# A change to a kernel

A Trainium2 kernel in raw Bass. Each change is traced through the code before it is run; then its result is given, and at the end why.

## The inputs

The reference program's inputs, by name, type and shape:

~~~text
x: float32 [8, 256, 256]
ctx_1024: float32 [8, 256, 256]
mask_BxS2_if1: int32 [8, 256]
mask_Bx1xS2_ik0: int32 [8, 1, 256]
g_xattn: float32 [4]
g_ffn: float32 [4]
L0_xattn_Wq: float32 [256, 256]
L0_xattn_Wk: float32 [256, 256]
L0_xattn_Wv: float32 [256, 256]
L0_xattn_Wcq: float32 [256, 256]
L0_xattn_Wck: float32 [256, 256]
L0_xattn_Wcv: float32 [256, 256]
L0_xattn_gamma: float32 [256]
L0_xattn_beta: float32 [256]
L0_xattn_W1: float32 [256, 256]
L0_xattn_b1: float32 [256]
L0_ffn_router_W: float32 [256, 15]
L0_ffn_router_b: float32 [15]
L0_ffn_sW1: float32 [256, 256]
L0_ffn_sb1: float32 [256]
L0_ffn_sW2: float32 [256, 256]
L0_ffn_sb2: float32 [256]
L0_ffn_eW1: float32 [15, 256, 256]
L0_ffn_eb1: float32 [15, 256]
L0_ffn_eW2: float32 [15, 256, 256]
L0_ffn_eb2: float32 [15, 256]
L1_xattn_Wq: float32 [256, 256]
L1_xattn_bq: float32 [256]
L1_xattn_Wk: float32 [256, 256]
L1_xattn_bk: float32 [256]
L1_xattn_Wv: float32 [256, 256]
L1_xattn_bv: float32 [256]
L1_xattn_Wo: float32 [256, 256]
L1_xattn_bo: float32 [256]
L1_ffn_gate_w: float32 [8, 256]
L1_ffn_expert_gate: float32 [8, 704, 256]
L1_ffn_expert_up: float32 [8, 704, 256]
L1_ffn_expert_down: float32 [8, 256, 704]
L1_ffn_shared_gate: float32 [704, 256]
L1_ffn_shared_up: float32 [704, 256]
L1_ffn_shared_down: float32 [256, 704]
L2_xattn_Wq: float32 [256, 256]
L2_xattn_bq: float32 [256]
L2_xattn_Wk: float32 [256, 256]
L2_xattn_bk: float32 [256]
L2_xattn_Wv: float32 [256, 256]
L2_xattn_bv: float32 [256]
L2_xattn_Wo: float32 [256, 256]
L2_xattn_bo: float32 [256]
L2_ffn_ln_gamma: float32 [256]
L2_ffn_ln_beta: float32 [256]
L2_ffn_Wr: float32 [8, 256]
L2_ffn_W12: float32 [8, 2048, 256]
L2_ffn_W3: float32 [8, 256, 1024]
L3_xattn_ln_gamma: float32 [256]
L3_xattn_ln_beta: float32 [256]
L3_xattn_w_q: float32 [256, 1024]
L3_xattn_w_kv: float32 [256, 2048]
L3_xattn_w_out: float32 [1024, 256]
L3_xattn_b_out: float32 [256]
L3_xattn_gate: float32 [1]
L3_ffn_shared_up: float32 [1, 256, 1024]
L3_ffn_shared_down: float32 [1, 1024, 256]
L3_ffn_routed_up: float32 [8, 256, 1024]
L3_ffn_routed_down: float32 [8, 1024, 256]
L3_ffn_router_w: float32 [256, 8]
~~~

## The kernel

This version passes the check below. Parts that the changes do not touch are left out, as marked.

~~~python
from contextlib import ExitStack
import numpy as np
import concourse.bass as bass
from concourse import mybir
from concourse.alu_op_type import AluOpType as ALU
F32 = mybir.dt.float32
F32R = mybir.dt.float32r
BF16 = mybir.dt.bfloat16
I32 = mybir.dt.int32
ACT = mybir.ActivationFunctionType
AX = mybir.AxisListType
P = 128
B = 8
S = 256
D = 256
N = B * S
T = N // P
KC = D // P
TB = S // P
BS = 128
XROWS = 64 * BS
BIG = 3.0e38
# ... lines 23 to 58 left out
        v.tensor_scalar(dst[:, t, :], src[:, t, :], st["mv"][:, t, 0:1], st["rstd"][:, t:t + 1],
                        ALU.subtract, ALU.mult)
# ... lines 61 to 65 left out
class Alloc:
# ... lines 67 to 77 left out
    def sem(self, name):
        self.sems.append(self.nc.alloc_semaphore(f"{self.name}_{name}"))
        return self.sems[-1]
def result_rows(E, K):
    return (N * K + E * (BS - 1)) // BS * BS
def moe_phase(nc, G, name, layer, E, K, FC, CG, R, NS, NRAW, EARLY, PER, glu, func, shared, w_dram, rw_dram, rb_dram=None,
# ... lines 84 to 97 left out
    UW = (2 if glu else 1) * HC
    CW = KC * UW + CG * D
# ... lines 100 to 105 left out
    NGA = 4 if LATE and glu else 8
# ... lines 107 to 118 left out
    x, ident = G["x"], G["ident"]
    tg = G["tanh_g"][:, 4 + layer:5 + layer]
    with ExitStack() as ctx:
        M = Alloc(nc, ctx, name)
        sb, ps, sem = M.sb, M.ps, M.sem
# ... lines 124 to 127 left out
        p_k, slot_r = G["p_k"], G["slot_r"]
# ... lines 129 to 139 left out
        bn, mv = (early("bn", [P, T, 6]), early("mv", [P, T, 2])) if layer == 0 else (None, G["mv"])
# ... lines 141 to 143 left out
        nT = [early(f"nT{q}", [P, KC, P]) for q in range(2)]
# ... lines 145 to 176 left out
        if LATE:
            gath = [sb(f"gath{q}", [P, K, D]) for q in range(NGA)]
        else:
            gath = [whi[:, :, :].rearrange("p r c -> p (r c)")[:, K * D * q:K * D * (q + 1)].bitcast(F32).rearrange("p (k d) -> p k d", k=K)
# ... lines 181 to 187 left out
        loaded, var_ready, rstd_ready, stats, n_ready, nt_turned, nT_ready, lg_ready = (sem(s) for s in (
# ... lines 189 to 221 left out
        def up_cols(g, k):
            at = g * CW + k * UW
            return slice(at, at + UW)
        def down_cols(g, c):
            at = g * CW + KC * UW + c * D
# ... lines 227 to 232 left out
        with nc.Block() as block:
# ... lines 234 to 280 left out
            def _(pool):
                def split_piece(u):
                    src, hi_, lo_ = pieces[u]
                    cols = raw[u % NRAW][:, 0:src.shape[1]]
# ... lines 285 to 314 left out
                if LATE:
                    at, q = loads[-1]
# ... lines 317 to 567 left out
            def _(v):
                def bc_e(a):
                    return a[:, :].rearrange("p (t o) -> p t o", o=1).broadcast_to([P, T, E])
                def moments(g):
                    if layer == 0:
                        for t in range(8 * g, 8 * g + 8):
                            v.bn_stats(bn[:, t, :], x[:, t, :])
                        v.drain()
                        for t in range(8 * g, 8 * g + 8):
                            v.bn_aggr(mv[:, t, :], bn[:, t, :])
                        v.drain()
                    r8 = slice(8 * g, 8 * g + 8)
                    v.tensor_scalar(tmp[:, r8], mv[:, r8, 1], 1e-5, None, ALU.add).then_inc(var_ready, 1)
# ... lines 581 to 929 left out
def setup_phase(nc, G, I):
    with ExitStack() as ctx:
        A = Alloc(nc, ctx, "set")
        loaded = A.sem("loaded")
        before = A.sb("before", [P, P])
# ... lines 935 to 956 left out
    G = {
        "x": A.sb("x", [P, T, D]),
        "ident": A.sb("ident", [P, P]),
        "identr": A.sb("identr", [P, P], F32R),
        "before_bf": A.sb("before_bf", [P, P], BF16),
        "ones_bf": A.sb("ones_bf", [P, P], BF16),
# ... lines 963 to 967 left out
        "p_k": [A.sb(f"p_{k}", [P, T]) for k in range(3)],
        "slot_r": A.sb("slot_r", [P, T, 3], I32),
        "tanh_g": A.sb("tanh_g", [P, 8]),
        "mv": A.sb("mv", [P, T, 2]),
# ... lines 972 to 977 left out
def moe_layer(nc, G, I, layer, jobs=(), out=None):
# ... lines 979 to 1033 left out
def load_split(nc, name, jobs, st_cols, loads=None, vector_first=None, scalar_first=None, pool_work=None):
    with ExitStack() as ctx:
        A = Alloc(nc, ctx, name)
# ... lines 1037 to 1080 left out
def wide_phase(nc, G, I, name, layer, K, rows, weights, w, inner, gate):
# ... lines 1082 to 1095 left out
    with ExitStack() as ctx:
        A = Alloc(nc, ctx, name)
        sb, ps, sem = A.sb, A.ps, A.sem
        hl = lambda n, shape: [sb(f"{n}_{h}", shape, F32R) for h in ("hi", "lo")]
        x, ident = G["x"], G["ident"]
        wq, wk, wv, wo = (w[n] for n in ("q", "k", "v", "o"))
        seen = sb("seen", [P, TB])
        tg, bo, gb, gate_sb = sb("tg", [P, 1]), sb("bo", [P, D]), sb("gb", [P, 2, D]), sb("gate", [P, 1])
        bn, mv = sb("bn", [P, T, 6]), sb("mv", [P, T, 2])
        root, root2, var, minus_half = (sb(n, [P, T]) for n in ("root", "root2", "var", "minus_half"))
        gath = sb("gath", [P, TB, K, D])
        QT, KT = hl("QT", [P, H, S]), hl("KT", [P, 8, S])
        V = hl("V", [P, TB, HD])
        n_sb = sb("n", [P, TB, D])
        nT, cT = hl("nT", [P, KC, S]), hl("cT", [P, KC, S])
# ... lines 1111 to 1118 left out
        loaded, tg_ready, cleared, c_in = (sem(n) for n in ("loaded", "tg_ready", "cleared", "c_in"))
        rows_in, rows_used, mv_ready, root_ready, biased, bo_ready = (
            sem(n) for n in ("rows_in", "rows_used", "mv_ready", "root_ready", "biased", "bo_ready"))
        s_ready, m_ready, e_done, r_done, n_done, t_ready, ph_done, pl_done, pv_done, oh_done, ol_done, out_ready = (
            sem(n) for n in ("s_ready", "m_ready", "e_done", "r_done", "n_done", "t_ready", "ph_done", "pl_done", "pv_done",
                             "oh_done", "ol_done", "out_ready"))
        n_ready, rd_ready, rd_hi, rd_done = (sem(n) for n in ("n_ready", "rd_ready", "rd_hi", "rd_done"))
        CUTS = [1, B - 1]
        PIECES = [*range(K), "stats", "means"]
        TAKE = dict(zip((*range(10 - 2 * (K - 1), 12, 2), 12, 13), PIECES))
# ... lines 1129 to 1141 left out
        def bc_t(a, n):
            return a.rearrange("p (o n) -> p o n", o=1).broadcast_to([P, TB, n])
        with nc.Block() as block:
            @block.sync
            def _(sp):
                def load_c(i, lo, nxt):
                    b = i + nxt
                    srcs = [G["ctxT"][h][b] if isinstance(b, int) else
                            G["ctxT"][h][bass.ds(sp.snap(b), 1)].rearrange("o p k s -> (o p) k s") for h in range(2)]
                    if not (isinstance(i, int) and i + nxt == 0):
                        wait_own(sp, rd_ready, i, lo, nxt - 1, "V1", 1, False)
                    for h in range(2):
                        sp.dma_start(cT[h][:, :, :].bitcast(F32), srcs[h]).then_inc(c_in, 16)
# ... lines 1155 to 1256 left out
            def _(act):
# ... lines 1258 to 1276 left out
                def round_(i, lo, turn, a, pos, kind, part):
                    bank = r_ps[pos % 2]
                    both = bank[:, :].rearrange("p (c s) -> p c s", c=2)
# ... lines 1280 to 1320 left out
            def _(v):
                def take_rows(b, piece):
                    tiles = range(TB * b, TB * b + TB)
                    if piece == 0:
                        v.wait_ge(rows_in, 16 * TB * K * (b + 1))
                    v.drain()
                    if piece == "stats":
                        for t in tiles:
                            ins = v.bn_stats(bn[:, t, :], x[:, t, :])
                    elif piece == "means":
                        for t in tiles:
                            ins = v.bn_aggr(mv[:, t, :], bn[:, t, :])
                        ins.then_inc(mv_ready, 1)
                    else:
                        for t in tiles:
                            ins = v.scalar_tensor_tensor(x[:, t, :], gath[:, t % TB, piece, :], G["p_k"][piece][:, t:t + 1], x[:, t, :], ALU.mult, ALU.add)
                        if piece == K - 1:
                            ins.then_inc(rows_used, 1)
# ... lines 1339 to 1363 left out
                def moments(b):
                    tiles = range(TB * b, TB * b + TB)
                    v.drain()
                    for t in tiles:
                        v.bn_stats(bn[:, t, :], x[:, t, :])
                    v.drain()
                    for t in tiles:
                        v.bn_aggr(G["mv"][:, t, :], bn[:, t, :])
                def residual(b, t, src):
                    if t == 0:
                        v.wait_ge(biased, b + 1)
                    xt = x[:, TB * b + t, :]
                    return v.scalar_tensor_tensor(xt, src, tg[:, 0:1], xt, ALU.mult, ALU.add)
                def round_(i, lo, a, pos, kind, part):
                    bank = r_ps[pos % 2]
                    both = bank[:, :].rearrange("p (c s) -> p c s", c=2)
# ... lines 1380 to 1385 left out
                    elif kind == "nT":
                        v.tensor_tensor(nT[1][:, part, :], bank[:, 0:S], nT[0][:, part, :].bitcast(F32), ALU.subtract).then_inc(rd_done, 1)
# ... lines 1388 to 1393 left out
                    elif kind == "kT":
                        v.tensor_tensor(KT[1][:, 2 * part:2 * part + 2, :], both, KT[0][:, 2 * part:2 * part + 2, :].bitcast(F32), ALU.subtract).then_inc(rd_done, 1)
                    else:
                        half = 512 * (kind == "V1")
                        v.tensor_tensor(V[1][:, part, half:half + 512], bank[:, :], V[0][:, part, half:half + 512].bitcast(F32), ALU.subtract).then_inc(rd_done, 1)
# ... lines 1399 to 1412 left out
                v.tensor_scalar(bo[:, :], bo[:, :], tg[:, :], None, ALU.mult).then_inc(bo_ready, 1)
# ... lines 1414 to 1443 left out
            def _(pool):
                def normalize(s):
                    pool.wait_ge(r_done, s + 1)
                    pool.tensor_tensor(p_sb[s % 4][:, :, :], p_sb[s % 4][:, :, :],
                                       ri[:, s % 4, :].rearrange("p (t o) -> p t o", o=1).broadcast_to([P, TB, S]), ALU.mult).then_inc(n_done, 1)
                def fetch(b, t):
                    if b > 0 and t == 0:
                        pool.wait_ge(rows_used, b)
                    for k in range(K):
                        pool.indirect_dma_start(out=gath[:, t, k, :], out_offset=None, in_=G["rows_y"][0:rows, :],
                                                in_offset=bass.IndirectOffsetOnAxis(ap=G["slot_r"][:, TB * b + t, k:k + 1], axis=0)
                                                ).then_inc(rows_in, 16)
                def roots(b, half):
                    r2 = slice(TB * b, TB * b + TB)
                    if half == 0:
                        pool.wait_ge(mv_ready, b + 1)
# ... lines 1460 to 1474 left out
                def norm(b, piece):
                    if piece == 0 and b == 1:
                        pool.wait_ge(rd_ready, FIRST.index(("nT", 1)) + 1)
                    elif piece == 0:
                        pool.wait_ge(rd_ready, PRO + (b - 2) * NRD + [r[1:] for r in BODY].index(("nT", 1)) + 1)
                    if piece < TB:
                        at = TB * b + piece
                        pool.tensor_scalar(n_sb[:, piece, :], x[:, at, :], mv[:, at, 0:1], root2[:, at:at + 1], ALU.subtract, ALU.mult)
                        pool.drain()
                    elif piece == TB:
                        pool.tensor_tensor(n_sb[:, :, :], n_sb[:, :, :], bc_t(gb[:, 0, :], D), ALU.mult)
                        pool.drain()
                    else:
                        pool.tensor_tensor(n_sb[:, :, :], n_sb[:, :, :], bc_t(gb[:, 1, :], D), ALU.add).then_inc(n_ready, 1)
                def add_bias(b):
                    pool.tensor_tensor(x_of(b), x_of(b), bc_t(bo[:, :], D), ALU.add).then_inc(biased, 1)
# ... lines 1491 to 1495 left out
                pool.drain().then_inc(cleared, 1)
# ... lines 1497 to 1502 left out
                pool.wait_ge(bo_ready, 1)
                for s in range(LEAD - 1):
                    normalize(s)
                for i in range(B):
                    for h in range(H):
# ... lines 1508 to 1512 left out
                        if i == 0 and h in (1, 2):
                            norm(1, 2 * h - 2)
                            norm(1, 2 * h - 1)
# ... lines 1516 to 1520 left out
                        if 0 < i < B - 1 and h in (0, 1):
                            norm(i + 1, 2 * h)
                            norm(i + 1, 2 * h + 1)
                        if h == 10:
                            add_bias(i)
def small_phase(nc, G, I, name, layer, K, rows, weights, w, mask, biases, rotary):
    H, dh, L = 16, 16, 8
    NS = B * H
    scale = 0.25
    NEG = -1.0e9 if rotary else -BIG
    QB = 384 if rotary else 512
    MC = 3 if rotary else 2
# ... lines 1533 to 1556 stand in the diff
        return 2 * b + 1 + ((kind == "k") == (b > 0))
    with ExitStack() as ctx:
        A = Alloc(nc, ctx, name)
        sb, ps, sem = A.sb, A.ps, A.sem
        hl = lambda n, shape: [sb(f"{n}_{h}", shape, F32R) for h in ("hi", "lo")]
        x, ident, identr = G["x"], G["ident"], G["identr"]
        wq, wk, wv, wo = (w[n] for n in ("q", "k", "v", "o"))
# ... lines 1564 to 1570 stand in the diff
        if rotary:
            cs = sb("cs", [P, TB, 3, 8])
            tri_f, tri, ident16 = sb("tri_f", [P, P]), sb("tri", [P, 2, P], BF16), sb("ident16", [P, P], BF16)
            bad, ok16, kq = sb("bad", [P, B, TB]), sb("ok16", [P, B, TB], BF16), sb("kq", [P, B, TB])
            dg, dgc = sb("dg", [P, B, TB, P], BF16), sb("dgc", [P, B, P], BF16)
            ind = sb("ind", [P, B, P])
            r1, r2, r3, r4 = (sb(f"turn{q}", [P, TB, D]) for q in range(4))
        n_sb = sb("n", [P, TB, D])
        nT, cT = hl("nT", [P, KC, S]), hl("cT", [P, KC, S])
        qf, kf = sb("qf", [P, TB, D]), sb("kf", [P, TB, D])
        qs, ks = (sb(n, [P, TB, H, 4, dh], F32R) for n in ("qs", "ks"))
        QT = [sb(f"QT{q}", [P, 2, H // 2, S], F32R) for q in range(2)]
        KT = [sb(f"KT{q}", [P, H // 2, S], F32R) for q in range(2)]
# ... lines 1584 to 1588 left out
        ri = sb("ri", [P, 16])
        o_sb = sb("o", [P, TB, D])
        OT = hl("OT", [P, 2, S])
        s_ps = [ps(f"s{q}", [P, 512]) for q in range(2)]
        t_ps = [ps(f"t{q}", [P, 512]) for q in range(2)]
        o_ps = [ps(f"o{q}", [P, 512]) for q in range(2)]
# ... lines 1595 to 1607 stand in the diff
            return bank[:, :].rearrange("p (c s) -> p c s", c=2)
        def rotate(e, b, kind, a1, a2):
            f = qf if kind == "q" else kf
            half = lambda y, i: y[:, :, :].rearrange("p t (h e d) -> p t h e d", e=2, d=8)[:, :, :, i, :]
            tab = lambda q, n: cs[:, :, q, :].rearrange("p t (o d) -> p t o d", o=1).broadcast_to([P, TB, n, 8])
            e.tensor_tensor(a1[:, :, :].rearrange("p t (h d) -> p t h d", d=8), f[:, :, :].rearrange("p t (h d) -> p t h d", d=8), tab(0, 32), ALU.mult)
# ... lines 1614 to 1617 left out
            if kind == "q":
                e.drain()
                for t in range(TB):
                    ins = e.tensor_scalar(f[:, t, :], f[:, t, :], kq[:, b, t:t + 1], None, ALU.mult)
            return ins
        def done(kind, b, part=0):
            return USED[(kind, b, part)]
        with nc.Block() as block:
            @block.sync
            def _(sp):
                def load_c(b):
                    if b > 0:
                        sp.wait_ge(rd_ready, POS[("v", b - 1, 0)] + 1)
                    for h in range(2):
# ... lines 1632 to 1640 stand in the diff
                            n = 4 * b + part
                            sp.wait_ge(mt_done, n + 1)
                            for e in range(2):
                                sp.dma_start(QT[b % 2][64 * e + 49:64 * e + 50, e, 2 * part:2 * part + 2, :].bitcast(F32),
                                             mT[n % 2][4 * e:4 * e + 4, :].bitcast(F32)).then_inc(row_in, 16)
                        if kind == "v" and b < B - 1:
                            load_c(b + 1)
            @block.tensor
            def _(pe):
                def scores(s):
                    b, h = divmod(s, H)
                    j = h // 4
                    if h % 4 == 0:
                        pe.wait_ge(rd_act, done("qT", b, j))
                        pe.wait_ge(rd_dve, done("kT", b, j))
                    if s == H:
                        pe.wait_ge(cleared, 2)
                    if s >= 2:
                        pe.wait_ge(m_done, s - 1)
                    bank, q, k = s_ps[s % 2], QT[b % 2], KT[b % 2]
                    if rotary:
# ... lines 1662 to 1668 left out
                    mm.then_inc(s_ready, 1)
                def shifted(s):
# ... lines 1671 to 1673 left out
                    if s >= 2:
                        pe.wait_ge(e_done, s - 1)
                    bank, q, k = t_ps[s % 2], QT[b % 2], KT[b % 2]
                    if rotary:
                        if s == 0:
                            pe.wait_ge(dg_done, 1)
# ... lines 1680 to 1686 left out
                    mm.then_inc(st_ready, 1)
                def values(s):
                    b, h = divmod(s, H)
                    g, half = h % 8, s // 8
                    if h == 0:
                        pe.wait_ge(rd_dve, done("v", b))
                    if g == 0 and half >= 2:
                        pe.wait_ge(on_done, half - 1)
# ... lines 1695 to 1700 left out
                    pe.wait_ge(e_done, s + 1)
# ... lines 1702 to 1706 left out
                    for i, (t, c, at) in enumerate(blocks):
                        mm = pe.matmul(out[:, t, g, :], p[:, at:at + P], v[:, c, h, :], start=(not rotary and g == 0 and i == 0),
                                       stop=(i == len(blocks) - 1), skip_group_check=True)
                    mm.then_inc(pv_done, 1)
                def project(bank, src, w_, swap=False):
                    for t in range(TB):
                        at = (1 - t if swap else t) * P
                        for k in range(KC):
                            mm = mm3(pe, bank[:, t * D:(t + 1) * D], [y[:, k, at:at + P] for y in src], [y[:, k, :] for y in w_],
                                     k == 0, k == KC - 1)
                    return mm
                def round_(kind, b, part):
                    pos = POS[(kind, b, part)]
                    bank = r_ps[pos % 2]
                    if pos >= 2:
                        before = ROUNDS[pos - 2][1:]
                        pe.wait_ge(rd_act if before[0] in ON_ACT else rd_dve, USED[before])
                    if kind == "nT":
                        pe.wait_ge(n_ready, b + 1)
                        for k in range(KC):
                            for t in range(TB):
                                mm = pe.transpose(bank[:, k * S + t * P:k * S + (t + 1) * P], n_sb[:, t, k * P:(k + 1) * P], ident[:, :])
                    elif kind == "q":
                        pe.wait_ge(rd_dve, done("nT", b))
                        mm = project(bank, nT, wq)
                    elif kind == "k":
                        pe.wait_ge(c_in, 32 * (b + 1))
                        mm = project(bank, cT, wk)
                    elif kind == "v":
# ... lines 1736 to 1742 stand in the diff
                            for t in range(TB):
                                at = c * S + (1 - t if kind == "qT" else t) * P
                                mm = pe.transpose(bank[:, at:at + P].bitcast(F32R), flat[:, t, (2 * part + c) * P:(2 * part + c + 1) * P], identr[:, :])
                    elif kind == "mt":
                        n = 4 * b + part
                        pe.wait_ge(mq_ready, n + 1)
                        mm = pe.transpose(bank[0:8, 0:P], mm_sb[n % 2][:, :, :, :].rearrange("p e a t -> p (e a t)"), ident[:, :])
                    elif kind == "OT":
                        pe.wait_ge(on_done, 2 * b + part + 1)
                        for t in range(TB):
                            mm = pe.transpose(bank[:, t * P:(t + 1) * P], o_sb[:, t, part * P:(part + 1) * P], ident[:, :])
                    else:
                        pe.wait_ge(rd_dve, done("OT", b, 1))
# ... lines 1756 to 1762 stand in the diff
                        pe.matmul(cnt[:, :, 1], G["ones_bf"][:, :], ok16[:, :, 0], start=False, stop=True, skip_group_check=True).then_inc(counted, 1)
                    if s == -8:
                        pe.wait_ge(cleared, 1)
                        if rotary:
                            pe.wait_ge(tri_ready, 1)
                    if rotary and s == -3:
                        pe.wait_ge(dg_done, 1)
                        for q in range(2):
                            pe.matmul(o_ps[q][:, :], G["ones_bf"][:, :], dgc[:, 4 * q:4 * q + 4, :], start=True, stop=True).then_inc(ind_ready, 1)
# ... lines 1772 to 1780 left out
            def _(act):
                def weights_of(s):
                    act.wait_ge(st_ready, s + 1)
                    if s >= 3:
                        act.wait_ge(pv_done, s - 2)
                    act.activation(p_sb[s % 3][:, :], t_ps[s % 2][:, 0:QB], ACT.Exp).then_inc(e_done, 1)
                def lay_hi(b, kind):
                    f, dst = (qf, qs) if kind == "q" else (kf, ks)
                    act.wait_ge(q_ready if kind == "q" else k_ready, b + 1)
                    if b > 0:
                        act.wait_ge(rd_ready, POS[(kind + "T", b - 1, 3)] + 1)
                    src = f[:, :, :].rearrange("p t (h d) -> p (t h) d", d=dh)
                    flat = dst[:, :, :, :, :].rearrange("p t h g d -> p (t h) g d")
                    src = src.rearrange("p n (o d) -> p n o d", o=1).broadcast_to([P, TB * H, 2, dh])
                    act.activation(flat[:, :, 0:2, :] if kind == "q" else flat[:, :, 0:3:2, :], src, ACT.Copy).then_inc(laid_hi, 1)
                def round_(kind, b, part):
                    pos = POS[(kind, b, part)]
                    bank = r_ps[pos % 2]
                    if kind == "nT":
                        act.wait_ge(rd_ready, pos + 1)
                        act.activation(nT[0][:, :, :], both(bank), ACT.Copy).then_inc(nT_hi, 1)
                    elif kind == "qT":
                        act.wait_ge(rd_ready, pos + 1)
                        if b >= 2:
                            act.wait_ge(st_ready, 16 * (b - 2) + 4 * part + 4)
# ... lines 1806 to 1808 left out
                    elif kind == "mt":
                        n = 4 * b + part
                        act.wait_ge(rd_ready, pos + 1)
# ... lines 1812 to 1814 left out
                        act.drain().then_inc(mt_done, 1)
                        act.drain().then_inc(rd_act, 1)
                    elif kind == "OT":
                        act.wait_ge(rd_ready, pos + 1)
                        act.activation(OT[0][:, part, :], bank[:, 0:S], ACT.Copy).then_inc(OT_hi, 1)
                act.dma_start(mi[:, :], mask).then_inc(masks_in, 16)
                if rotary:
                    act.dma_start(cs[:, :, :, :], I["rotary"]).then_inc(tables_in, 16)
                    act.dma_start(tri_f[:, :], I["causal"][:, 0, 0:P]).then_inc(tables_in, 16)
                act.dma_start(bo[:, :], weights["bo"].rearrange("(a d) -> a d", a=1).broadcast_to([P, D])).then_inc(bo_in, 16)
# ... lines 1825 to 1841 left out
            def _(v):
                def largest(s):
                    b, h = divmod(s, H)
                    n, e, a = s // 4, h % 2, h % 4 // 2
                    v.wait_ge(s_ready, s + 1)
                    if h % 4 == (3 if rotary else 0) and n >= 2:
                        v.wait_ge(rd_ready, POS[("mt", (n - 2) // 4, (n - 2) % 4)] + 1)
                    m = m3 if rotary else mm_sb[n % 2]
                    v.tensor_reduce(m[:, e, a, :], s_ps[s % 2][:, 0:QB].rearrange("p (c k) -> p c k", c=MC), AX.X, ALU.max).then_inc(m_done, 1)
                    if h % 4 == 3:
                        if rotary:
# ... lines 1853 to 1855 left out
                        v.drain().then_inc(mq_ready, 1)
                def lay_lo(b, kind):
                    f, dst = (qf, qs) if kind == "q" else (kf, ks)
                    v.wait_ge(laid_hi, turn_of(b, kind))
                    src = f[:, :, :].rearrange("p t (h d) -> p (t h) d", d=dh)
                    flat = dst[:, :, :, :, :].rearrange("p t h g d -> p (t h) g d")
                    lo, hi = (2, 0) if kind == "q" else (1, 0)
                    v.tensor_tensor(flat[:, :, lo, :], src, flat[:, :, hi, :].bitcast(F32), ALU.subtract).then_inc(laid_lo, 1)
                def normalize(half):
                    b, g = divmod(half, 2)
                    v.wait_ge(pv_done, 8 * half + 8)
                    if half >= 2:
                        v.wait_ge(rd_ready, POS[("OT", b - 1, g)] + 1)
                    o = o_ps[half % 2][:, 0:16 * (dh + 1)].rearrange("p (n c) -> p n c", c=dh + 1)
                    v.reciprocal(ri[:, :], o[:, :, dh])
                    v.drain()
                    out = o_sb[:, :, g * P:(g + 1) * P].rearrange("p t (h d) -> p t h d", d=dh)
# ... lines 1873 to 1898 stand in the diff
                    for t in tiles:
                        v.bn_aggr(G["mv"][:, t, :], bn[:, t, :])
                def round_(kind, b, part):
                    pos = POS[(kind, b, part)]
                    bank = r_ps[pos % 2]
                    if kind == "nT":
                        v.wait_ge(nT_hi, b + 1)
                        v.tensor_tensor(nT[1][:, :, :], both(bank), nT[0][:, :, :].bitcast(F32), ALU.subtract).then_inc(rd_dve, 1)
                    elif kind in ("q", "k"):
                        v.wait_ge(rd_ready, pos + 1)
                        f, j = (qf, 0) if kind == "q" else (kf, 1)
                        if b > 0:
                            v.wait_ge(laid_hi, turn_of(b - 1, kind))
                        v.scalar_tensor_tensor(f[:, :, :], both(bank), scale if kind == "q" else 1.0, bc_t(b3[:, j, :]), ALU.mult, ALU.add)
                        v.drain().then_inc(rd_dve, 1)
                        if rotary and b == 0 and kind == "q":
                            v.wait_ge(kq_done, 1)
                            rotate(v, 0, "q", r3, r4).then_inc(q_ready, 1)
                        elif rotary:
                            v.drain().then_inc(f_raw, 1)
                        else:
                            v.drain().then_inc(q_ready if kind == "q" else k_ready, 1)
                    elif kind == "v":
                        v.wait_ge(rd_ready, pos + 1)
                        if b >= 2:
                            v.wait_ge(pv_done, 16 * (b - 1))
                        heads = lambda a: a.rearrange("p t (h d) -> p t h d", d=dh)
                        v.tensor_tensor(vp[b % 2][:, :, :, 0:dh], heads(both(bank)), heads(bc_t(b3[:, 2, :])), ALU.add).then_inc(rd_dve, 1)
                    elif kind == "kT":
                        v.wait_ge(rd_ready, pos + 1)
                        if b >= 2:
                            v.wait_ge(st_ready, 16 * (b - 2) + 4 * part + 4)
                        v.tensor_copy(KT[b % 2][:, 2 * part:2 * part + 2, :], both(bank)).then_inc(rd_dve, 1)
                    elif kind == "OT":
                        v.wait_ge(OT_hi, 2 * b + part + 1)
# ... lines 1934 to 1946 stand in the diff
                    v.tensor_scalar(flat(bad), mi[:, :], 0.0, None, ALU.is_equal)
# ... lines 1948 to 1954 stand in the diff
                    v.drain().then_inc(kq_done, 1)
# ... lines 1956 to 1962 stand in the diff
                        v.tensor_scalar(flat(kq), flat(kq), 1.0, 0.0, ALU.add, ALU.max)
# ... lines 1964 to 1988 stand in the diff
                    if b > 0:
                        pool.wait_ge(rd_ready, POS[("nT", b - 1, 0)] + 1)
                    r2 = slice(TB * b, TB * b + TB)
                    pool.wait_ge(mv_ready, b + 1)
                    pool.tensor_scalar(var[:, r2], mv[:, r2, 1], 1e-5, None, ALU.add)
                    pool.drain()
                    pool.tensor_tensor(rstd[:, r2], var[:, r2], minus_half[:, r2], ALU.pow)
                    pool.drain()
                    for t in range(TB):
                        at = TB * b + t
                        ins = pool.tensor_scalar(n_sb[:, t, :], x[:, at, :], mv[:, at, 0:1], rstd[:, at:at + 1], ALU.subtract, ALU.mult)
                    ins.then_inc(n_ready, 1)
                def fetch(b):
                    if b > 0:
                        pool.wait_ge(rows_used, b)
                    for t in range(TB):
                        for k in range(K):
# ... lines 2006 to 2022 stand in the diff
                    for e in range(2):
                        pool.drain()
                        pool.memset(QT[q][64 - 64 * e:128 - 64 * e, e, :, :].bitcast(F32), 0.0)
                fetch(0)
                pool.memset(minus_half[:, :], -0.5)
                for y in (qs, ks):
                    pool.memset(y[:, :, :, 3, :].bitcast(F32), 0.0)
                pool.drain()
                if not rotary:
                    pool.memset(qs[:, :, :, 3, 0].bitcast(F32), 1.0)
                pool.memset(ks[:, :, :, 3, 1].bitcast(F32), 1.0)
                for q in range(2):
                    pool.memset(vp[q][:, :, :, dh].rearrange("p c h -> p (c h)"), 1.0)
                pool.drain()
# ... lines 2037 to 2054 stand in the diff
                    if rotary:
                        turn_in(b, "q")
                        turn_in(b, "k")
# ... lines 2058 to 2067 stand in the diff
        return {"q": I["L1_Wq"], "k": I["L1_Wk"], "v": I["L1_Wv"], "o": I["L1_Wo"], "bo": I["L1_xattn_bo"]}
    if layer == 2:
        return {"q": I["L2_xattn_Wq"], "k": I["L2_xattn_Wk"], "v": I["L2_xattn_Wv"], "o": I["L2_Wo"], "bo": I["L2_xattn_bo"]}
    return {"q": I["L3_xattn_w_q"], "k": I["L3_w_k"], "v": I["L3_w_v"], "o": I["L3_xattn_w_out"], "bo": I["L3_xattn_b_out"]}
def attention_layer(nc, G, I, layer, w=None):
    if layer == 0:
# ... lines 2074 to 2082 left out
def single_phase(nc, G, I, name, weights, rows):
# ... lines 2084 to 2087 left out
    PRODUCTS = ["nT", "QT", "KT", "cT", "V", "S", "cKT", "pT", "A", "cV", "hT", "cQT", "cS", "cpT", "cA", "h2T", "F"]
    NP = len(PRODUCTS)
    at = PRODUCTS.index
    SPLIT = [p for p in PRODUCTS if p not in ("S", "A", "cS", "cA", "F")]
    NK = T // NT
    when = lambda k, name: k // 2 * NP + {"n": at("cA") + 0.5 - NP, "tail": NP + at("QT") + 0.5}.get(name, at(name) if name in PRODUCTS else 0)
    ORDER = sorted(((when(k, name), k, name) for k in range(NK) for name in ["n", "tail", *PRODUCTS]), key=lambda s: s[:2])
    ROWS = {"hT": 1, "h2T": 2}
    with ExitStack() as ctx:
        A = Alloc(nc, ctx, name)
        sb, sem = A.sb, A.sem
        hl = lambda n, shape: [sb(f"{n}_{h}", shape, F32R) for h in ("hi", "lo")]
        x, ident, tg = G["x"], G["ident"], G["tanh_g"][:, 0:1]
# ... lines 2101 to 2110 left out
        xT, QT, KT, V, pT, cT = (hl_u(n) for n in ("xT", "QT", "KT", "V", "pT", "cT"))
        c_raw, h2_sb = per("c_raw", [P, NT, D]), per("h2", [P, NT, D])
        st_n = [{n: sb(f"n_{n}{u}", shape) for n, shape in (("bn", [P, 4, 6]), ("mv", [P, 4, 2]), ("rstd", [P, 4]), ("tmp", [P, 4]), ("nb", [P, 4]))} for u in U]
        nm, rs, ri = (per(n, [P, NT]) for n in ("nm", "rs", "ri"))
        st = [{"bn": sb(f"bn{u}", [P, 4, 6]), "mv": sb(f"mv{u}", [P, 4, 2]), "rstd": sb(f"rstd{u}", [P, 4]), "tmp": sb(f"tmp{u}", [P, 4])} for u in U]
# ... lines 2116 to 2118 left out
        per_sem = lambda n: [sem(f"{n}{u}") for u in U]
        var_ready, rstd_ready, product, hi_done, used, n_stats, n_ready, rows_ready, m_ready, e_ready, c_in, c_out, gated, unit_done = (
            per_sem(n) for n in ("var_ready", "rstd_ready", "product", "hi_done", "used", "n_stats", "n_ready", "rows_ready", "m_ready", "e_ready", "c_in", "c_out", "gated", "unit_done"))
        loaded = sem("loaded")
# ... lines 2123 to 2129 left out
        with nc.Block() as block:
            @block.sync
            def _(sp):
                for dst, src in zip((gamma, beta, b1), rows):
                    sp.dma_start(dst[:, :], src.rearrange("(a d) -> a d", a=1).broadcast_to([P, D])).then_inc(loaded, 16)
# ... lines 2135 to 2139 left out
        def store_c(sp, k):
            sp.wait_ge(used[k % 2], k // 2 * NP + at("cT") + 1)
# ... lines 2142 to 2144 left out
        with nc.Block() as block:
            @block.sync
            def _(sp):
                for k in range(T // NT):
                    u = k % 2
                    if k >= 2:
                        sp.wait_ge(product[u], (k // 2 - 1) * NP + at("cT") + 1)
# ... lines 2152 to 2158 left out
            def _(pe):
# ... lines 2160 to 2183 left out
                for _, k, name in ORDER:
                    u, i = k % 2, k // 2
                    if name in PRODUCTS:
                        if name == "nT":
                            before(u, i, name, None)
                            pe.wait_ge(n_ready[u], i + 1)
# ... lines 2190 to 2228 left out
            def _(act):
                for _, k, name in ORDER:
                    u, i = k % 2, k // 2
                    if name == "n":
# ... lines 2233 to 2236 left out
                        ins.then_inc(n_ready[u], 1)
                    if name in PRODUCTS:
                        if name in SPLIT:
                            if name == "cT" and k >= 2:
                                act.wait_ge(c_out[u], i * 64)
                            act.wait_ge(product[u], i * NP + at(name) + 1)
# ... lines 2243 to 2252 left out
            def _(v):
# ... lines 2254 to 2263 left out
                def norm(u, dst, src):
                    s = st[u]
                    statistics(u, s, src, 1e-3)
                    for t in range(NT):
                        v.scalar_tensor_tensor(src[:, t, :], src[:, t, :], s["mv"][:, t, 0:1], gamma[:, :], ALU.subtract, ALU.mult)
                    v.drain()
                    v.wait_ge(rstd_ready[u], roots[u])
                    for t in range(NT):
                        ins = v.scalar_tensor_tensor(dst[:, t, :], src[:, t, :], s["rstd"][:, t:t + 1], beta[:, :], ALU.mult, ALU.add)
                    return ins
                for _, k, name in ORDER:
# ... lines 2275 to 2284 left out
                    else:
                        src = bank(u, i, name)
                        tiles = rows4(src[:, :, :])
# ... lines 2288 to 2343 left out
        G = globals_of(nc, Alloc(nc, ctx, "g"))
# ... lines 2345 to 2351 left out
        moe_layer(nc, G, I, 3, out=out)
# ... lines 2353 to 2357 left out
    I = {name[3:]: nc.dram_tensor(name, a.shape, mybir.dt.from_np(a.dtype), kind="ExternalInput").ap()
         for name, a in arrays.items()}
# ... lines 2360 to 2363 left out
~~~

## The check

Each version is built for the chip and then run in the instruction-level simulator with its race detector on. The run must end, and the outputs must be finite and agree with the reference within bounds. A version can fail by a data race, a semaphore race, a deadlock, NaN or inf, wrong values, a read of memory that it has not written, or a refusal by the build. The simulator fills memory that was never written with NaN and refuses most reads of bytes that still belong to an earlier tile.

## Change 1, to the kernel above

~~~diff
--- before.py
+++ after.py
@@ -1533,24 +1533,18 @@
     plan = [(-11, "nT", 0), (-10, "q", 0), (-9, "k", 0), (1, "v", 0), (2, "qT", 0), (4, "kT", 0), (8, "qT", 1), (9, "kT", 1),
             (11, "qT", 2), (12, "kT", 2), (13, "qT", 3), (14, "kT", 3), (13, "mt", 0), (17, "mt", 1), (21, "mt", 2), (25, "mt", 3),
             (26, "OT", 0), (34, "OT", 1), (35, "out", 0)]
-    own = [{("k", 0): -14, ("v", 0): -13, **{("kT", j): -12 for j in range(4)}, ("nT", 0): -10, ("q", 0): -9, ("v", 1): 1},
+    own = [{("k", 0): -12, ("v", 0): -11, ("nT", 0): -10, ("q", 0): -9, ("v", 1): 1},
            {("nT", 0): -7, ("q", 0): -6, ("k", 0): -5, ("qT", 0): 5, ("kT", 0): 6}] + [{}] * (B - 2)
     ROUNDS = sorted(((16 * (b - 1) + own[b].get((kind, part), at), kind, b, part) for b in range(B) for at, kind, part in plan),
                     key=lambda r: r[0])
     POS = {r[1:]: i for i, r in enumerate(ROUNDS)}
-    LAY = {(16 * (b - 1) + (-2 if (kind == "q") == (b > 0) else -1) + 5 * (b == 1)): (b, kind) for b in range(B) for kind in ("q", "k")
-           if (b, kind) != (0, "k")} | {-28: (0, "k")}
+    LAY = {(16 * (b - 1) + (-2 if (kind == "q") == (b > 0) else -1) + 5 * (b == 1)): (b, kind) for b in range(B) for kind in ("q", "k")}
     ON_ACT = ("qT", "mt")
     USED = {}
     for r in ROUNDS:
         USED[r[1:]] = 1 + sum((k in ON_ACT) == (r[1] in ON_ACT) for k, _, _ in USED)
     FIRST, LAST = ROUNDS[0][0], ROUNDS[-1][0] + 1
-    TAKE = {}
-    for b in range(B):
-        for q, piece in enumerate([*range(K), "stats", "means"]):
-            off = -20 if K == 2 else (-21, -20, -19, -16, -16)[q] if b == 2 else (-26, -25, -19, -16, -16)[q]
-            at = (-29, -11)[b] if b < 2 else 16 * (b - 1) + off
-            TAKE.setdefault(at, []).append((b, piece))
+    TAKE = [-27, -11, *(16 * (b - 1) - 20 for b in range(2, B))]
     def rounds_at(s):
         return [r[1:] for r in ROUNDS if r[0] == s]
     def turn_of(b, kind):
@@ -1564,7 +1558,6 @@
         bn, mv = sb("bn", [P, T, 6]), sb("mv", [P, T, 2])
         rstd, var, minus_half = (sb(n, [P, T]) for n in ("rstd", "var", "minus_half"))
         gath = sb("gath", [P, TB, K, D])
-        biased, bo_ready, km_ready = sem("biased"), sem("bo_ready"), sem("km_ready")
         tg, bo, b3 = sb("tg", [P, 1]), sb("bo", [P, D]), sb("b3", [P, 3, D])
         mi = sb("mi", [P, B * TB], I32)
         km = sb("km", [P, B * TB])
@@ -1595,13 +1588,14 @@
         r_ps = [ps(f"r{q}", [P, 512]) for q in range(2)]
         loaded, masks_in, tables_in, bo_in, c_in, row_in = (sem(n) for n in ("loaded", "masks_in", "tables_in", "bo_in", "c_in", "row_in"))
         rows_in, rows_used, mv_ready = (sem(n) for n in ("rows_in", "rows_used", "mv_ready"))
+        biased = sem("biased")
         masked, counted, kq_done, dg_done, ind_ready, ind_done = (
             sem(n) for n in ("masked", "counted", "kq_done", "dg_done", "ind_ready", "ind_done"))
-        n_ready, aux_q, aux_k, f_raw, q_ready, k_ready, laid_hi, laid_lo = (
-            sem(n) for n in ("n_ready", "aux_q", "aux_k", "f_raw", "q_ready", "k_ready", "laid_hi", "laid_lo"))
+        n_ready, aux_done, f_raw, q_ready, k_ready, laid_hi, laid_lo = (
+            sem(n) for n in ("n_ready", "aux_done", "f_raw", "q_ready", "k_ready", "laid_hi", "laid_lo"))
         tri_ready, cleared, rd_ready, rd_act, rd_dve, nT_hi, OT_hi = (sem(n) for n in ("tri_ready", "cleared", "rd_ready", "rd_act", "rd_dve", "nT_hi", "OT_hi"))
-        s_ready, m_done, mq_ready, mt_done, st_ready, e_done, pv_done, on_done = (
-            sem(n) for n in ("s_ready", "m_done", "mq_ready", "mt_done", "st_ready", "e_done", "pv_done", "on_done"))
+        s_ready, m_done, mq_ready, mt_done, st_ready, e_done, pv_done, on_done, x_done = (
+            sem(n) for n in ("s_ready", "m_done", "mq_ready", "mt_done", "st_ready", "e_done", "pv_done", "on_done", "x_done"))
         def bc_t(a):
             return a.rearrange("p (o n) -> p o n", o=1).broadcast_to([P, TB, D])
         def both(bank):
@@ -1632,9 +1626,9 @@
                         sp.dma_start(cT[h][:, :, :].bitcast(F32), G["ctxT"][h][b]).then_inc(c_in, 16)
                 def row(dst, src):
                     sp.dma_start(dst, src.rearrange("(a d) -> a d", a=1).broadcast_to([P, D])).then_inc(loaded, 16)
+                load_c(0)
                 for q in (1, 2, 0):
                     row(b3[:, q, :], biases[q])
-                load_c(0)
                 for s in range(FIRST, LAST):
                     for kind, b, part in rounds_at(s):
                         if kind == "mt":
@@ -1736,7 +1730,7 @@
                         mm = project(bank, cT, wv)
                     elif kind in ("qT", "kT"):
                         if part == 0:
-                            pe.wait_ge(aux_q if kind == "qT" else aux_k, b + 1)
+                            pe.wait_ge(aux_done, b + 1)
                             pe.wait_ge(laid_lo, turn_of(b, kind[0]))
                         flat = (qs if kind == "qT" else ks)[:, :, :, :, :].rearrange("p t h g d -> p t (h g d)")
                         for c in range(2):
@@ -1756,7 +1750,7 @@
                         mm = project(bank, OT, wo, swap=True)
                     mm.then_inc(rd_ready, 1)
                 for s in range(FIRST, max(LAST, NS + 2)):
-                    if rotary and s == -28:
+                    if rotary and s == -26:
                         pe.wait_ge(masked, 1)
                         cnt = t_ps[0][:, 0:B * TB].rearrange("p (b t) -> p b t", t=TB)
                         pe.matmul(cnt, G["before_bf"][:, :], ok16[:, :, :], start=True, stop=False, skip_group_check=True)
@@ -1873,26 +1867,23 @@
                     o4 = o_ps[half % 2][:, 0:16 * (dh + 1)].rearrange("p (t h c) -> p t h c", t=2, h=8)
                     r4 = ri[:, :].rearrange("p (t h o) -> p t h o", t=2, o=1).broadcast_to([P, 2, 8, dh])
                     v.tensor_tensor(out, o4[:, :, :, 0:dh], r4, ALU.mult).then_inc(on_done, 1)
-                def take_rows(b, piece):
-                    tiles = range(TB * b, TB * b + TB)
-                    if piece == 0:
-                        v.wait_ge(rows_in, 16 * TB * K * (b + 1))
-                    v.drain()
-                    if piece == "stats":
-                        for t in tiles:
-                            ins = v.bn_stats(bn[:, t, :], x[:, t, :])
-                    elif piece == "means":
-                        for t in tiles:
-                            ins = v.bn_aggr(mv[:, t, :], bn[:, t, :])
-                        ins.then_inc(mv_ready, 1)
-                    else:
-                        for t in tiles:
-                            ins = v.scalar_tensor_tensor(x[:, t, :], gath[:, t % TB, piece, :], G["p_k"][piece][:, t:t + 1], x[:, t, :], ALU.mult, ALU.add)
-                        if piece == K - 1:
-                            ins.then_inc(rows_used, 1)
+                def take_rows(b):
+                    v.wait_ge(rows_in, 16 * TB * K * (b + 1))
+                    for k in range(K):
+                        for t in range(TB):
+                            at = TB * b + t
+                            v.scalar_tensor_tensor(x[:, at, :], gath[:, t, k, :], G["p_k"][k][:, at:at + 1], x[:, at, :], ALU.mult, ALU.add)
+                        v.drain()
+                    v.drain().then_inc(rows_used, 1)
+                    for t in range(TB * b, TB * b + TB):
+                        v.bn_stats(bn[:, t, :], x[:, t, :])
+                    v.drain()
+                    for t in range(TB * b, TB * b + TB):
+                        ins = v.bn_aggr(mv[:, t, :], bn[:, t, :])
+                    ins.then_inc(mv_ready, 1)
                 def moments(b):
                     tiles = range(TB * b, TB * b + TB)
-                    v.drain()
+                    v.wait_ge(biased, b + 1)
                     for t in tiles:
                         v.bn_stats(bn[:, t, :], x[:, t, :])
                     v.drain()
@@ -1934,13 +1925,11 @@
                         v.tensor_tensor(OT[1][:, part, :], bank[:, 0:S], OT[0][:, part, :].bitcast(F32), ALU.subtract).then_inc(rd_dve, 1)
                     elif kind == "out":
                         v.wait_ge(rd_ready, pos + 1)
-                        v.wait_ge(biased, b + 1)
                         xb = x[:, TB * b:TB * b + TB, :]
-                        v.scalar_tensor_tensor(xb, both(bank), tg[:, 0:1], xb, ALU.mult, ALU.add).then_inc(rd_dve, 1)
+                        v.scalar_tensor_tensor(xb, both(bank), tg[:, 0:1], xb, ALU.mult, ALU.add)
+                        v.drain().then_inc(rd_dve, 1)
+                        v.drain().then_inc(x_done, 1)
                 v.tensor_copy(tg[:, :], G["tanh_g"][:, layer:layer + 1])
-                for e in range(2):
-                    v.memset(QT[0][64 - 64 * e:128 - 64 * e, e, :, :].bitcast(F32), 0.0)
-                v.drain().then_inc(cleared, 1)
                 v.wait_ge(masks_in, 16)
                 if rotary:
                     flat = lambda y: y[:, :, :].rearrange("p b t -> p (b t)")
@@ -1948,7 +1937,7 @@
                     v.drain()
                     v.tensor_scalar(flat(ok16), flat(bad), -1.0, 1.0, ALU.mult, ALU.add)
                     v.drain().then_inc(masked, 1)
-                v.tensor_scalar(km[:, :], mi[:, :], 0.0, NEG, ALU.is_equal, ALU.mult).then_inc(km_ready, 1)
+                v.tensor_scalar(km[:, :], mi[:, :], 0.0, NEG, ALU.is_equal, ALU.mult)
                 v.wait_ge(loaded, 48)
                 v.tensor_scalar(b3[:, 0, :], b3[:, 0, :], scale, None, ALU.mult)
                 if not rotary:
@@ -1956,7 +1945,7 @@
                 for s in range(FIRST, max(LAST, NS + 2)):
                     if 0 <= s + L < NS:
                         largest(s + L)
-                    if rotary and s == -28:
+                    if rotary and s == -26:
                         v.wait_ge(counted, 1)
                         v.tensor_tensor(flat(kq), t_ps[0][:, 0:B * TB], flat(bad), ALU.subtract)
                         v.drain()
@@ -1964,25 +1953,20 @@
                         v.drain()
                         v.tensor_scalar(flat(kq), flat(kq), 1.0, None, ALU.min)
                         v.drain().then_inc(kq_done, 1)
-                    if s == -12:
+                    if s == 0:
                         v.wait_ge(bo_in, 16)
-                        v.tensor_scalar(bo[:, :], bo[:, :], tg[:, :], None, ALU.mult).then_inc(bo_ready, 1)
-                    if rotary and s == -10:
-                        v.tensor_tensor(dg[:, :, :, :].rearrange("p b t k -> p (b t) k"), ident[:, :].rearrange("p (o k) -> p o k", o=1).broadcast_to([P, B * TB, P]),
-                                        flat(kq).rearrange("p (n o) -> p n o", o=1).broadcast_to([P, B * TB, P]), ALU.mult)
-                        v.drain()
-                        v.tensor_tensor(dgc[:, :, :], ident[:, :].rearrange("p (o k) -> p o k", o=1).broadcast_to([P, B, P]), dg[:, :, 0, :], ALU.subtract)
-                        v.drain().then_inc(dg_done, 1)
+                        v.tensor_scalar(bo[:, :], bo[:, :], tg[:, :], None, ALU.mult)
                     if s in LAY:
                         lay_lo(*LAY[s])
                     for r in rounds_at(s):
                         round_(*r)
-                    for piece in TAKE.get(s, ()):
-                        take_rows(*piece)
+                    if s in TAKE:
+                        take_rows(TAKE.index(s))
                     if s >= 9 and (s - 9) % 8 == 0 and (s - 9) // 8 < 2 * B:
                         normalize((s - 9) // 8)
-                    if s >= 19 and s % 16 == 3:
-                        moments((s - 19) // 16)
+                    if s >= 24 and s % 16 == 8:
+                        moments((s - 24) // 16)
+                moments(B - 1)
             @block.gpsimd
             def _(pool):
                 def norm(b):
@@ -2006,17 +1990,17 @@
                             pool.indirect_dma_start(out=gath[:, t, k, :], out_offset=None, in_=G["rows_y"][0:rows, :],
                                                     in_offset=bass.IndirectOffsetOnAxis(ap=G["slot_r"][:, TB * b + t, k:k + 1], axis=0)
                                                     ).then_inc(rows_in, 16)
-                def aux(b, kind):
+                def aux(b):
                     if b > 0:
-                        pool.wait_ge(rd_ready, POS[(kind + "T", b - 1, 3)] + 1)
+                        pool.wait_ge(rd_ready, POS[("kT", b - 1, 3)] + 1)
                     for t in range(TB):
                         cols = lambda y: y[:, TB * b + t:TB * b + t + 1].broadcast_to([P, H])
-                        if kind == "k":
-                            pool.tensor_copy(ks[:, t, :, 3, 0], cols(km))
-                        elif rotary:
+                        if rotary:
                             pool.tensor_copy(qs[:, t, :, 3, 0], kq[:, b, t:t + 1].broadcast_to([P, H]))
-                    pool.drain().then_inc(aux_q if kind == "q" else aux_k, 1)
+                        pool.tensor_copy(ks[:, t, :, 3, 0], cols(km))
+                    pool.drain().then_inc(aux_done, 1)
                 def add_bias(b):
+                    pool.wait_ge(x_done, b + 1)
                     xb = x[:, TB * b:TB * b + TB, :]
                     pool.tensor_tensor(xb, xb, bc_t(bo[:, :]), ALU.add).then_inc(biased, 1)
                 def clear(q):
@@ -2037,18 +2021,24 @@
                 def turn_in(b, kind):
                     pool.wait_ge(f_raw, 2 * b + (kind == "k"))
                     rotate(pool, b, kind, r1, r2).then_inc(q_ready if kind == "q" else k_ready, 1)
-                pool.wait_ge(km_ready, 1)
-                aux(0, "k")
+                norm(0)
+                pool.wait_ge(kq_done, 1)
+                aux(0)
                 if rotary:
                     pool.wait_ge(tables_in, 32)
                     turn_in(0, "k")
-                norm(0)
-                pool.wait_ge(kq_done, 1)
-                aux(0, "q")
                 fetch(1)
+                clear(0)
+                pool.drain().then_inc(cleared, 1)
+                if rotary:
+                    for b in range(B):
+                        for t in range(TB):
+                            pool.tensor_scalar(dg[:, b, t, :], ident[:, :], kq[:, b, t:t + 1], None, ALU.mult)
+                    pool.drain()
+                    for b in range(B):
+                        pool.tensor_tensor(dgc[:, b, :], ident[:, :], dg[:, b, 0, :], ALU.subtract)
+                    pool.drain().then_inc(dg_done, 1)
                 norm(1)
-                pool.wait_ge(bo_ready, 1)
-                add_bias(0)
                 for b in range(1, B):
                     if b < B - 1:
                         fetch(b + 1)
@@ -2058,10 +2048,12 @@
                     if b == 1:
                         clear(1)
                         pool.drain().then_inc(cleared, 1)
-                    aux(b, "q")
-                    aux(b, "k")
                     if b < B - 1:
                         norm(b + 1)
+                    aux(b)
+                    if b >= 2:
+                        add_bias(b - 2)
+                for b in (B - 2, B - 1):
                     add_bias(b)
 def head_sources(I, layer):
     if layer == 1:
~~~

### Trace

1. The diff, in order.
- Schedule: `own` for b=0 (k, v later, kT at default), `LAY` without the -28 special case, `TAKE` now a list of steps.
- Semaphores: `km_ready`, `bo_ready`, `aux_q`, `aux_k` go; `aux_done`, `x_done` come; `biased` moves.
- Sync: `load_c(0)` before the three `row` loads.
- PE: qT/kT wait `aux_done`; count matmuls (`t_ps[0]`) at -26.
- Vector: whole-block `take_rows(b)`, `moments` waits `biased`, `out` increments `x_done`, QT[0] memsets removed, kq at -26, bo scaled at 0, `dg`/`dgc` removed.
- Pool: one `aux(b)`, `add_bias` after `x_done`, start-up reordered, `clear(0)` and `dg`/`dgc` added, `add_bias(b - 2)` in the loop.

2. Schedule by hand. For b=0 the base is -16: k -28, v -27, nT -26, q -25, qT0 -14, kT0 -12, qT1 -8, kT1 -7, qT2 -5, kT2 -4, qT3 and mt0 -3, kT3 -2. FIRST is -28. `LAY` gives (0,k) -18, (0,q) -17, (1,q) 3, (1,k) 4, (2,q) 14, (2,k) 15. `turn_of` yields 1, 2, 3, 4, which matches. `TAKE` is -27, -11, -4, 12, ... 76, all distinct, so `TAKE.index(s)` gives b.

3. Does start-up deadlock? Vector at -28 finishes k and increments `f_raw` to 1; at -27 `take_rows(0)` waits for `rows_in`, fed by `fetch(0)`, which Pool issues first. `mv_ready` becomes 1, so `norm(0)` runs. PE at -26 waits `masked`, given by Vector before its loop, then counts; Vector at -26 takes `counted` and gives `kq_done` before its nT round. Pool then passes `kq_done`, `aux(0)`, `tables_in`, `turn_in(0, "k")` (`f_raw` is 1), giving `k_ready` before the -18 lay. `fetch(1)` needs `rows_used` 1, given at -27. No cycle.

4. The printed PE loop puts the count ahead of the remaining work of step -26. Even if nT stood first, it would need only `norm(0)`, which precedes the `kq_done` wait on Pool. Closed.

5. Are km and kq written before `aux` reads them? `km_ready` is gone, but `pool.wait_ge(kq_done, 1)` precedes `aux(0)`, and Vector's `v.drain().then_inc(kq_done, 1)` follows the km write. In the non-rotary form the same increment stands after km. Ordered.

6. Merged `aux`: it rewrites both qs and ks column 3, yet waits only for `("kT", b - 1, 3)`. Is qT(b-1,3) still reading qs? qT3 is at offset 13 and kT3 at 14, on one PE counter. The Trainium skill's TensorE page says matmuls complete in program order, so the kT count covers qT. The other slots (0 to 2) belong to the lays and are disjoint.

7. `clear(0)` on Pool against the rounds: it writes partitions 64:128 for e=0 and 0:64 for e=1. The mt row DMA hits 64e+49 of slot e, which is the other half. The hidden activation lines 1806-1808 put qT into QT; their halves are not printed, but the diff leaves them alone, and the same split coexists with `clear(1)`. `cleared` is now raised by Pool twice in order; PE waits 1 at s=-8 and 2 at `s == H`.

8. `dg`: Pool multiplies ident by `kq[:, b, t:t + 1]`, drains, then forms dgc from dg, drains, increments. All operands are SBUF and each Pool core reads only its own partitions, so the cross-core hazard on the Trainium skill's GPSIMD page does not arise. PE waits `dg_done` at -3 and in `shifted(0)`. The later t_ps[0] matmuls also follow Vector's kq read through `kq_done` and `dg_done`.

9. Steady loop, b=1. `fetch(2)`: rows_used 2 at step -11. `turn_in(1,*)`: f_raw 2, 3 at -6, -5. `norm(2)`: mv_ready 3 at -4, nT(1) at -7. `aux(1)`: kT(0,3) at -2, before qT(1,0) at 5. All run before their consumers.

10. Middle trip, b=2. `fetch(3)`: rows_used 3 at -4. `turn_in(2,*)`: steps 6, 7. `norm(3)`: nT(2) at 5, mv_ready 4 at 12. `aux(2)`: kT(1,3) at 14, before qT(2,0) at 18. `add_bias(0)`: x_done 1 from out(0) at 19. `moments(0)` at 24 waits biased 1. Between 19 and 24 PE needs nT(3) at 21, whose `n_ready` 4 Pool gave before blocking. `take_rows(4)` at 28 needs `fetch(4)`, issued after `add_bias(0)`; out(0) does not depend on it. Each later trip shifts by 16.

11. Last trip. At b=7 fetch and norm are skipped; `add_bias(5)`, then 6 and 7. out(7) is at 131 and LAST is 132. `moments` in the loop covers s=24 to 120, b=0 to 6; `moments(B - 1)` follows. Count 8 of 8.

12. x and bo: out drains before `x_done`, Pool adds and increments `biased`, Vector then reads for moments. bo is scaled at s=0; out(0) at 19 drains before `x_done`, so Pool sees scaled bo. The sum x + tg·out + tg·bo is unchanged. In `take_rows`, drains separate each k, the statistics, and the gath release by `rows_used`; `rows_in` never mixes batches, since `fetch(b)` waits `rows_used` b.

13. Moved wait: who orders `cs` before Vector's `rotate(v, 0, "q", r3, r4)`? Formerly Pool waited `tables_in` 32 before `norm(0)`, so `n_ready` carried that order to Vector. Now `norm(0)` precedes the wait, and no printed Vector line waits on `tables_in`. The remaining path is Activation: tri must be made from `tri_f`, DMA'd under the same `tables_in`, and printed Pool and Vector code does not make it, so left-out lines 1825-1841 presumably wait 32. If that stands before Activation's loop, `nT_hi` gives Vector the order at -26, ahead of q at -25. The deciding lines are left out, so this stays a possible race, not a shown one.

14. Weighing: counters, buffers and ends agree, and no cycle was found. The riskiest changed order is that of Vector's read of `cs` in q(0); `v.wait_ge(nT_hi, b + 1)` closes it provided Activation's table wait comes before its nT round. The forecast is a pass, with a data race as the leftover risk.

Verdict before the run: it passes the check (chance of passing: 77 in 100).

### Result

The version passed the check. It also gave the right result on a Trainium2 chip.

## Why change 1 passed

A near version failed with a data race:

~~~text
RaceCondition: Single-core race (core 0)
READ(g_x) without proper synchronization with prior op WRITE(g_x) which is Pool instruction #251, but this READ is only synchronized with Pool instructions through #250.
Prior Instruction I-14496 :  PL TensorTensor wait:S[att1_x_done]>=1 out=[dt.float32@g_x_set:[[4096, 128], [1, 512]]] in=[dt.float32@g_x_set:[[4096, 128], [1, 512]], dt.float32@att1_bo_set:[[256, 128], [0, 2], [1, 256]]] op=AluOpType.add 
Current Instruction I-13559 : DVE BNStats out=[dt.float32@att1_bn_set:[[96, 128], [1, 6]]] in=[dt.float32@g_x_set:[[4096, 128], [1, 256]]] 
~~~

From that version to this one:

~~~diff
--- before.py
+++ after.py
@@ -1589,4 +1589,5 @@
         loaded, masks_in, tables_in, bo_in, c_in, row_in = (sem(n) for n in ("loaded", "masks_in", "tables_in", "bo_in", "c_in", "row_in"))
         rows_in, rows_used, mv_ready = (sem(n) for n in ("rows_in", "rows_used", "mv_ready"))
+        biased = sem("biased")
         masked, counted, kq_done, dg_done, ind_ready, ind_done = (
             sem(n) for n in ("masked", "counted", "kq_done", "dg_done", "ind_ready", "ind_done"))
@@ -1883,5 +1884,5 @@
                 def moments(b):
                     tiles = range(TB * b, TB * b + TB)
-                    v.drain()
+                    v.wait_ge(biased, b + 1)
                     for t in tiles:
                         v.bn_stats(bn[:, t, :], x[:, t, :])
@@ -1964,6 +1965,7 @@
                     if s >= 9 and (s - 9) % 8 == 0 and (s - 9) // 8 < 2 * B:
                         normalize((s - 9) // 8)
-                    if s >= 19 and s % 16 == 3:
-                        moments((s - 19) // 16)
+                    if s >= 24 and s % 16 == 8:
+                        moments((s - 24) // 16)
+                moments(B - 1)
             @block.gpsimd
             def _(pool):
@@ -2001,5 +2003,5 @@
                     pool.wait_ge(x_done, b + 1)
                     xb = x[:, TB * b:TB * b + TB, :]
-                    pool.tensor_tensor(xb, xb, bc_t(bo[:, :]), ALU.add)
+                    pool.tensor_tensor(xb, xb, bc_t(bo[:, :]), ALU.add).then_inc(biased, 1)
                 def clear(q):
                     for e in range(2):
~~~

The riskiest place is the change of order on `x`. In the earlier kernel Pool added the bias first: `out` held `v.wait_ge(biased, b + 1)`, and `moments` then read what Vector itself had written, behind `v.drain()`. Now Pool is the last writer: `out` raises `x_done`, `add_bias` waits on it and rewrites the block, and `moments` reads that block with `bn_stats`. A drain on Vector says nothing about Pool.

Two lines keep it right. `add_bias` ends with `.then_inc(biased, 1)`, and `moments(b)` begins with `v.wait_ge(biased, b + 1)`.

The near version lacked both, and its `moments` began with only `v.drain()`. Its message names the pair: Pool `TensorTensor` I-14496, waiting on `att1_x_done`, writes `g_x`; `BNStats` I-13559 on DVE reads it, synchronized with Pool only through #250 while the write is #251. The deciding rule is in the message, and the skill pages agree: engines run in parallel and only semaphores order them.

The new wait does not hang. `out(0)` raises `x_done` at 19, before `moments(0)` at 24, and what Pool does before `add_bias(0)` needs no step later than 19.

The trace in hindsight. The forecast was right. Step 12 decided it: `out` drains before `x_done`, Pool adds and raises `biased`, and Vector waits before its statistics. Steps 10 and 11 show that this wait cannot hang, with all eight `moments` calls made.

Step 13 rested on left-out Activation lines for the order of `cs` before Vector's rotation. The clean run of the race detector settles that some order exists in the forms that were run, but not which line gives it. Step 7 also leaned on unprinted `qT` lines, and its clearing came out clean in the same run. The right result on the chip was reported separately.

To carry over. When an update of a shared buffer moves to another engine after the old last writer, check that each later reader on another engine in the same Block waits, directly or through other engines' waits, on a semaphore raised by the new last writer; a drain on the reader's own engine does not order it.
